# A change to a kernel

A Trainium2 kernel in Tile for eight cores. Each change is traced through the code before it is run; then its result is given, and at the end why.

## The inputs

From the reference program:

~~~python
kernel_name = 'mk_conv_attn_hybrid_d2_conv_nchw512_r2_37b21f'
~~~

The reference program's inputs, by name, type and shape, before any split over the cores:

~~~text
x: bfloat16 [16, 256, 32, 32]
L0_conv_Wq: bfloat16 [32, 256]
L0_conv_bq: bfloat16 [32]
L0_conv_Wk: bfloat16 [32, 256]
L0_conv_bk: bfloat16 [32]
L0_conv_Wv: bfloat16 [32, 256]
L0_conv_bv: bfloat16 [32]
L0_conv_Wo: bfloat16 [256, 32]
L0_conv_bo: bfloat16 [256]
L0_conv_gamma: bfloat16 [1]
L1_attn_K1_w: bfloat16 [256, 256]
L1_attn_K1_b: bfloat16 [256]
L1_attn_Q1_w: bfloat16 [256, 256]
L1_attn_K2_w: bfloat16 [256, 256]
L1_attn_K2_b: bfloat16 [256]
L1_attn_Q2_w: bfloat16 [256, 256]
L1_attn_V_w: bfloat16 [256, 256]
L1_attn_lambda_q1: bfloat16 [8, 1]
L1_attn_lambda_k1: bfloat16 [8, 1]
L1_attn_lambda_q2: bfloat16 [8, 1]
L1_attn_lambda_k2: bfloat16 [8, 1]
L1_attn_gn_w: bfloat16 [256]
L1_attn_gn_b: bfloat16 [256]
L1_attn_out_w: bfloat16 [256, 256]
L1_attn_out_b: bfloat16 [256]
L1_ffn_router: bfloat16 [256, 8]
L1_ffn_shared_gate: bfloat16 [256, 128]
L1_ffn_shared_up: bfloat16 [256, 128]
L1_ffn_shared_down: bfloat16 [128, 256]
L1_ffn_W_gate: bfloat16 [8, 256, 128]
L1_ffn_W_up: bfloat16 [8, 256, 128]
L1_ffn_W_down: bfloat16 [8, 128, 256]
~~~

## The kernel

This version passes the check below. Parts that the changes do not touch are left out, as marked.

~~~python
import concourse.bass as bass
from concourse import mybir
from concourse.kernels.custom_comms.operand import get_peer_info
from concourse.libnrt import PhysicalAddress
from concourse.replica_groups import logical_to_physical_core_id
BF = mybir.dt.bfloat16
F32 = mybir.dt.float32
I32 = mybir.dt.int32
AF = mybir.ActivationFunctionType
ALU = mybir.AluOpType
AX = mybir.AxisListType
NB = 2
C = 256
N = 1024
H = 8
E = 8
SCALE = 1.0 / (32.0 ** 0.5)
def input_shard_spec():
    return {"x": (("core_a", "core_b", "hbm"), None, None, None)}
def kernel(tc, ins, outs):
    nc = tc.nc
    out = outs[0]
    V, S, G, T, D = nc.vector, nc.scalar, nc.gpsimd, nc.tensor, nc.sync
    from contextlib import ExitStack
    with ExitStack() as ctx:
        ctx.enter_context(nc.allow_low_precision(reason="bf16 activations"))
        W = ctx.enter_context(tc.tile_pool(name="w", bufs=1))
# ... lines 28 to 34 stand in the diff
        cnt[0] += 1
        return f"{s}{cnt[0]}"
    def wt(shape, dt=BF, name="w"):
        n = nm(name)
        return W.tile(shape, dt, name=n, tag=n)
    def psS():
        return P.tile([128, 1024], F32, name=nm("pS"), tag="S", bufs=3)
    fl = {"i": 0, "o": None, "hold": None}
    def psF():
        fl["i"] = fl["i"] ^ 1 if fl["o"] is None else fl["o"] ^ 1
        return P.tile([128, 512], F32, name=nm("pF"), tag=f"F{fl['i']}", bufs=1)[:]
    def psO():
        fl["o"] = (fl["i"] if fl["hold"] is None else fl["hold"]) ^ 1
        return P.tile([128, 512], F32, name=nm("pO"), tag=f"F{fl['o']}", bufs=1)
    def pieces(ps_fn, start=0, width=512):
        n = 512
        for c in range(0, width, n):
# ... lines 52 to 64 stand in the diff
    bk4 = wt([128, 1])
    nc.scalar.dma_start(out=bk4[:], in_=ins["L0_conv_bk"].rearrange("(c o z) -> c o z", o=1, z=1).to_broadcast([32, 4, 1]))
    bq_b = wt([128, 32])
    D.dma_start(out=bq_b[:], in_=row_bcast(ins["L0_conv_bq"], 32))
    wv_ext = wt([32, 257])
    D.dma_start(out=wv_ext[:, 0:256], in_=ins["L0_conv_Wv"][:, :])
    D.dma_start(out=wv_ext[:, 256:257], in_=ins["L0_conv_bv"].rearrange("(c o) -> c o", o=1))
    wo_n = wt([128, 2, 32])
    D.dma_start(out=wo_n[:], in_=ins["L0_conv_Wo"].rearrange("(m p) c -> p m c", p=128))
    gam = wt([128, 1])
    nc.scalar.dma_start(out=gam[:], in_=row_bcast(ins["L0_conv_gamma"], 1))
    bo_c = wt([128, 2])
    D.dma_start(out=bo_c[:], in_=ins["L0_conv_bo"].rearrange("(m p) -> p m", p=128))
    def col2(name):
        t = wt([128, 2])
        D.dma_start(out=t[:], in_=ins[name].rearrange("(m p) -> p m", p=128))
# ... lines 81 to 84 left out
        D.dma_start(out=t[:], in_=ins[f"L1_attn_{n}_w"].rearrange("(m p) c -> p m c", p=128))
# ... lines 86 to 88 left out
    kb = {"K1": col2("L1_attn_K1_b")}
# ... lines 90 to 96 left out
        D.dma_start(out=lam_in[:, i, :], in_=row_bcast(ins["L1_attn_lambda_" + n].rearrange("a b -> (a b)"), 8))
    xt1 = wt([128, 2, N], name="x")
    D.dma_start(out=xt1[:], in_=xsrc[1])
    x_sb.append(xt1)
    gnw, gnb, outb = col2("L1_attn_gn_w"), col2("L1_attn_gn_b"), col2("L1_attn_out_b")
    rout = wt([128, 2, 8])
    D.dma_start(out=rout[:], in_=ins["L1_ffn_router"].rearrange("(k p) e -> p k e", p=128))
# ... lines 104 to 106 left out
    for t, nsh, nex in ((wg, "gate", "W_gate"), (wu, "up", "W_up")):
        D.dma_start(out=t[:, 0, :, :], in_=ins["L1_ffn_shared_" + nsh].rearrange("(k p) h -> p k h", p=128))
        D.dma_start(out=t[:, 1:9, :, :].rearrange("p e k h -> p (e k) h"), in_=ins["L1_ffn_" + nex].rearrange("e (k p) h -> p (e k) h", p=128))
    D.dma_start(out=wd[:, 0, :], in_=ins["L1_ffn_shared_down"][:, :])
    D.dma_start(out=wd[:, 1:9, :], in_=ins["L1_ffn_W_down"].rearrange("e h c -> h e c"))
    ident = wt([128, 128], name="ident")
    G.memset(ident[:], 0.0)
    G.affine_select(out=ident[:], in_=ident[:], compare_op=ALU.not_equal, fill=1.0, base=0,
                    pattern=[[-1, 128]], channel_multiplier=1)
    cen = wt([128, 2, 256], name="cen")
    V.memset(cen[:], -1.0 / 256)
    for k in range(2):
        V.tensor_scalar(cen[:, k, 128 * k:128 * k + 128], ident[:], -1.0 / 256, None, ALU.add)
    eye2 = wt([128, 2, 256], name="eye2")
# ... lines 121 to 128 stand in the diff
    V.memset(grp[:], 0.0)
    for i in range(2):
        V.memset(grp[64 * i:64 * i + 64, 64 * i:64 * i + 64], 1.0 / 64)
    vone = []
    for b in range(NB):
# ... lines 134 to 200 stand in the diff
        yi = small([128, n], I32, name="rsi")
        V.tensor_scalar(yi[:], v[:].bitcast(I32), 1, None, ALU.logical_shift_right)
        V.tensor_scalar(yi[:], yi[:], -1.0, float(0x5F3759DF), ALU.mult, ALU.add)
        y = yi[:].bitcast(F32)
        for it in range(2):
            t = small([128, n], name="rst")
            V.tensor_tensor(t[:], y, y, ALU.mult)
            V.scalar_tensor_tensor(t[:], v[:], -0.5, t[:], ALU.mult, ALU.mult)
            y2 = small([128, n], name="rsy")
            V.scalar_tensor_tensor(y2[:], t[:], 1.5, y, ALU.add, ALU.mult)
            y = y2[:]
        return y
    def tmp4(name):
# ... lines 214 to 220 stand in the diff
                G.tensor_tensor(sq[:, m, sl], tcen[:, m, sl], tcen[:, m, sl], ALU.mult)
            else:
                S.activation(sq[:, m, sl], tcen[:, m, sl], AF.Square)
        def inv_std(hs):
            n = 4 * len(hs)
            ps = ps_fn()
            for j in range(n):
                for k in range(2):
                    c = 512 * hs[0] + 128 * j
                    T.matmul(ps[:, j:j + 1], sq[:, k, c:c + 128], ones_col[:], start=(j == 0 and k == 0), stop=(j == n - 1 and k == 1), skip_group_check=True)
            r = rsqrt(ps[:, 0:n], n, 1e-5, None)
            hi = small([128, n], BF, name="rhi")
            V.tensor_copy(hi[:], r)
            lo = small([128, n], BF, name="rlo")
            V.tensor_tensor(lo[:], r, hi[:], ALU.subtract)
            return r, hi, lo
        def scale(hf, hi, lo, j0):
            for pb, sl in pieces(ps_fn, 512 * hf):
                n = (sl.stop - sl.start) // 128
                for j in range(n):
                    o = pb[:, 128 * j:128 * j + 128]
                    jj = sl.start // 128 - j0 + j
                    T.matmul(o, hi[:, jj:jj + 1].to_broadcast([128, 128]), ident[:], start=True, stop=False, skip_group_check=True)
                    T.matmul(o, lo[:, jj:jj + 1].to_broadcast([128, 128]), ident[:], start=False, stop=True, skip_group_check=True)
                for m in range(2):
                    V.tensor_tensor(dst[:, m, sl], tcen[:, m, sl], pb, ALU.mult)
        if fill:
            for hf in range(2):
# ... lines 249 to 254 stand in the diff
            for hf in range(2):
# ... lines 256 to 269 stand in the diff
        pk = ps_fn()
        for rr in range(4):
            for k in range(2):
                T.matmul(pk[:, 0:256], wkpad[:, k, rr, :], x[:, k, 256 * rr:256 * rr + 256], start=(rr == 0 and k == 0), stop=(rr == 3 and k == 1))
        kt = A2.tile([128, 8, 32], F32, name=nm("kt"), tag="kt")
        V.tensor_scalar(kt[:].rearrange("p j d -> p (j d)"), pk[:, 0:256], bk4[:, 0:1], None, ALU.add)
        yield 1.3
        pq = ps_fn()
        for j in range(8):
            for k in range(2):
                lhs = x[:, k, :].rearrange("p (h j) -> p h j", j=8)[:, :, j]
                T.matmul(pq[:, 32 * j:32 * j + 32], lhs, wqkvT[:, k, 0:32], start=(k == 0), stop=(k == 1))
        qt = A2.tile([128, 8, 32], F32, name=nm("qt"), tag="qt")
        V.tensor_tensor(qt[:], pq[:, 0:256].rearrange("p (j d) -> p j d", j=8), bq_b[:].rearrange("p (o d) -> p o d", o=1).to_broadcast([128, 8, 32]), ALU.add)
# ... lines 284 to 295 left out
        at = small([32, 32], F32, name="l0at")
# ... lines 297 to 299 left out
        m1l = A2.tile([32, 256], BF, name=nm("m1l"), tag="m1l")
        pm = ps_fn()
        T.matmul(pm[0:32, 0:256], at[:], wv32[:, 0:256], start=True, stop=True)
        V.tensor_scalar(m1[:, 0:256], pm[0:32, 0:256], gam[0:32, 0:1], None, ALU.mult)
        V.scalar_tensor_tensor(m1l[:], pm[0:32, 0:256], gam[0:32, 0:1], m1[:, 0:256], ALU.mult, ALU.subtract)
        pm = ps_fn()
        T.matmul(pm[0:32, 0:1], at[:], wv32[:, 256:257], start=True, stop=True)
        V.tensor_scalar(m1[:, 256:257], pm[0:32, 0:1], gam[0:32, 0:1], None, ALU.mult)
        yield 2.4
        wc = A2.tile([128, 2, 256], BF, name=nm("weffc"), tag="weffc", bufs=1)
        wcl = A2.tile([128, 2, 256], BF, name=nm("weffl"), tag="weffl", bufs=1)
        wp = A2.tile([128, 2, 256], BF, name=nm("weff"), tag="weff")
        for k in range(2):
            ks = slice(128 * k, 128 * k + 128)
            po_ = ps_fn()[:, 0:256]
            T.matmul(po_, m1[:, ks], woTc[:], start=True, stop=False)
            T.matmul(po_, m1l[:, ks], woTc[:], start=False, stop=False)
            T.matmul(po_, m1[:, ks], woTl[:], start=False, stop=False)
# ... lines 318 to 324 stand in the diff
        beff = A2.tile([128, 2], F32, name=nm("beff"), tag="beff")
        V.tensor_tensor(beff[:], pb[:, 0:2], gbo[:], ALU.add)
        pb = ps_fn()
        for m in range(2):
            T.matmul(pb[:, m:m + 1], woTc[:, 128 * m:128 * m + 128], m1[:, 256:257], start=True, stop=True)
        beffc = small([128, 2], name="beffc")
# ... lines 331 to 336 stand in the diff
                for pc, sl in pieces(ps_fn, 512 * hf):
                    fl["hold"] = fl["i"]
                    for wi, w_ in enumerate((wc, wcl)):
                        for k in range(2):
                            T.matmul(pc, w_[:, k, ms], x[:, k, sl], start=(wi == 0 and k == 0), stop=(wi == 1 and k == 1))
                        if wi == 0 and ps_fn is psF:
                            yield 0.0
                    fl["hold"] = None
                    V.tensor_scalar(tcn[:, m, sl], pc, beffc[:, m:m + 1], None, ALU.add)
# ... lines 346 to 399 stand in the diff
    for n in ("K1", "K2"):
        t = wt([128, 2], F32)
        V.tensor_copy(t[:], kb[n][:])
        kb32[n] = t
    def attn(b):
        qk, v = st[b]["qk"], vone[b]
        o = A2.tile([128, 8, C], BF, name=nm("o"), tag="o")
        st[b]["o"] = o
        units = [(hg, qc, s, kp) for hg in range(2) for qc in range(4) for s in range(2) for kp in range(4)]
        live = {}
        def scores(u):
# ... lines 411 to 413 left out
            yield (b, "K" + n, hg, kp // 2)
            qq, kk = (qk["Q1"], qk["K1"]) if s == 0 else (qk["Q2"], qk["K2"])
            ps = [psS(), psS()]
# ... lines 417 to 428 left out
        def av(u):
# ... lines 430 to 436 left out
            for h in range(4):
                for k2 in range(2):
                    for qt in range(2):
                        first = kp == 0 and h == 0 and k2 == 0 and qt == 0
# ... lines 441 to 475 left out
    def stage_gn(b, k, ps_fn):
        o = st[b]["o"]
        if k == 0:
            st[b].update(oT=A2.tile([128, 2, N], BF, name=nm("oT"), tag="oT"), wA=A2.tile([128, 2, 256], BF, name=nm("wA"), tag="wA"),
# ... lines 480 to 493 left out
        ex = small([128, 2], name="bex")
# ... lines 495 to 513 left out
    def stage_post(b, ps_fn):
        oT, wA, wAc, bc = (st[b][n] for n in ("oT", "wA", "wAc", "bc"))
        pb = ps_fn()
        for m in range(2):
            for k in range(2):
                T.matmul(pb[:, m:m + 1], outTc[:, k, 128 * m:128 * m + 128], bc[:, k:k + 1], start=(k == 0), stop=(k == 1))
        biasc = A2.tile([128, 2], F32, name=nm("biasc"), tag="biasc")
        V.tensor_tensor(biasc[:], pb[:, 0:2], outbc[:], ALU.add)
        pb = ps_fn()
        for m in range(2):
            for k in range(2):
                T.matmul(pb[:, m:m + 1], wT["out"][:, k, 128 * m:128 * m + 128], bc[:, k:k + 1], start=(k == 0), stop=(k == 1))
        bias = A2.tile([128, 2], F32, name=nm("bias"), tag="bias")
        V.tensor_tensor(bias[:], pb[:, 0:2], outb32[:], ALU.add)
        yield 1.2
        btot = A2.tile([128, 2], F32, name=nm("btot"), tag="btot")
# ... lines 530 to 535 stand in the diff
                    for k in range(2):
# ... lines 537 to 573 stand in the diff
        yout[2 * b + hf] = yo
        for m in range(2):
            ms = slice(128 * m, 128 * m + 128)
            for py, sl in pieces(ps_fn, 512 * hf):
                fl["hold"] = fl["i"]
                for k in range(2):
                    T.matmul(py, wp[:, k, ms], x[:, k, sl], start=(k == 0), stop=False)
                for k in range(2):
# ... lines 582 to 588 stand in the diff
                yield 0.0
    def halves(ap):
        return ap.rearrange("p (q c) -> p q c", q=2)
    def bcast_cw(b, ps_fn):
        cw = st[b]["cw"]
        cwT = A2.tile([8, N], BF, name=nm("cwT"), tag="cwT", bufs=1)
        for hf in range(2):
            for pc, sl in pieces(ps_fn, 512 * hf):
                for c in range(sl.start, sl.stop, 128):
                    T.matmul(pc[0:8, c - sl.start:c - sl.start + 128], cw[:, c // 128, :], ident[:], start=True, stop=True)
                V.tensor_copy(cwT[:, sl], pc[0:8, :])
            D.dma_start(out=cwd[b, hf], in_=cwT[:, 512 * hf:512 * hf + 512])
            yield 1.0
    def load_cb(b, hf, whole=False):
        r = []
        for q in range(2):
            cb = A2.tile([128, 4, 512], BF, name=nm("cb"), tag="tmp4", bufs=3)
# ... lines 606 to 608 left out
    def stage_ffn_fill(b, ps_fn, ship):
        xn2 = st[b]["xn2"]
        yield from bcast_cw(b, ps_fn)
        for hf in range(2):
            sl = slice(512 * hf, 512 * hf + 512)
            cb = load_cb(b, hf)
            hh = A2.tile([128, 2, 9, 256], BF, name=nm("hh"), tag="hh", bufs=1)
            for e in range(9):
                g = A2.tile([128, 512], BF, name=nm("g"), tag="g", bufs=3)
                for pg, cs in pieces(ps_fn, 512 * hf):
                    for k in range(2):
                        T.matmul(pg, wg[:, e, k, :], xn2[:, k, cs], start=(k == 0), stop=(k == 1))
                    V.tensor_copy(g[:, cs.start - 512 * hf:cs.stop - 512 * hf], pg)
                th = A2.tile([128, 512], F32, name=nm("th"), tag="th", bufs=2)
                S.activation(th[:], g[:], AF.Tanh, scale=0.5)
                yield 0.0
                gu = A2.tile([128, 512], BF, name=nm("gu"), tag="gu", bufs=2)
                for pu, cs in pieces(ps_fn, 512 * hf):
                    for k in range(2):
                        T.matmul(pu, wu[:, e, k, :], xn2[:, k, cs], start=(k == 0), stop=(k == 1))
                    rl = slice(cs.start - 512 * hf, cs.stop - 512 * hf)
                    V.scalar_tensor_tensor(gu[:, rl], g[:, rl], 0.5, pu, ALU.mult, ALU.mult)
                if e == 0:
                    V.scalar_tensor_tensor(hh[:, :, e, :], halves(th[:]), 1.0, halves(gu[:]), ALU.add, ALU.mult)
                else:
                    gt = A2.tile([128, 512], BF, name=nm("gt"), tag="gt", bufs=2)
                    V.scalar_tensor_tensor(gt[:], th[:], 1.0, gu[:], ALU.add, ALU.mult)
                    G.tensor_tensor(hh[:, :, e, :], halves(gt[:]), halves(cb[e - 1]), ALU.mult)
                yield 0.0
            yield from ffn_out(b, hf, hh, ps_fn)
            for qh in range(2):
                ship(2 * b + hf, qh, yout[2 * b + hf])
            yield 0.0
    def stage_ffn_tail(b, ship):
        xn2 = st[b]["xn2"]
        x, oT, wA, wp, btot = (x_sb[b],) + tuple(st[b][k] for k in ("oT", "wA", "weff", "btot"))
# ... lines 645 to 648 left out
        def gates(q, es):
            sl = slice(256 * q, 256 * q + 256)
            hf, rl = q // 2, slice(256 * (q % 2), 256 * (q % 2) + 256)
            hh[q] = hall[:, q % 2]
            for e in range(es.start, es.stop, 2):
                n = min(2, es.stop - e)
                p = psS()[:].rearrange("p (z e q) -> p z e q", z=2, e=2)
                for z, w_ in enumerate((wg, wu)):
                    for i in range(n):
                        for k in range(2):
                            T.matmul(p[:, z, i, :], w_[:, e + i, k, :], xn2[:, k, sl], start=(k == 0), stop=(k == 1))
                g = A2.tile([128, 2, 256], BF, name=nm("g"), tag="g", bufs=3)
                S.activation(g[:, 0:n, :], p[:, 0, 0:n, :], AF.Silu)
                hv = hh[q][:, e:e + n, :]
                V.tensor_tensor(hv, g[:, 0:n, :], p[:, 1, 0:n, :], ALU.mult)
        def weigh(q):
            hf, rl = q // 2, slice(256 * (q % 2), 256 * (q % 2) + 256)
            for i in range(2):
                hv = hh[q][:, 1 + 4 * i:5 + 4 * i, :]
                V.tensor_tensor(hv, hv, cbs[hf][i][:, :, rl], ALU.mult)
        def outs_(q):
            sl = slice(256 * q, 256 * q + 256)
            hf, rl = q // 2, slice(256 * (q % 2), 256 * (q % 2) + 256)
            py = psF()
            for m in range(2):
                ms = slice(128 * m, 128 * m + 128)
                p = py[:, 256 * m:256 * m + 256]
                for k in range(2):
                    T.matmul(p, wp[:, k, ms], x[:, k, sl], start=(k == 0), stop=False)
                for k in range(2):
                    T.matmul(p, wA[:, k, ms], oT[:, k, sl], start=False, stop=False)
# ... lines 680 to 686 stand in the diff
            cbs[hf] = load_cb(b, hf, True)
        gates(0, range(6, 9))
        for q in range(4):
            if q < 3:
                gates(q + 1, range(0, 4))
            weigh(q)
            outs_(q)
            ship(2 * b + q // 2, q % 2, yo[q // 2])
            if q < 3:
                gates(q + 1, range(4, 9))
    yout = {}
    cwd = nc.dram_tensor("cwd", [NB, 2, 8, 512], BF)
    recv = nc.dram_tensor("recv", [4, 2, 8, 128, 2, 256], BF)
    zt = wt([128, 512])
    G.memset(zt[:], 0.0)
    def zero_recv():
        for blk in range(4):
            for r in range(1, 8):
                G.dma_start(out=recv[blk, :, r].rearrange("q p m c -> p q (m c)"), in_=zt[:].rearrange("p (o c) -> p o c", o=1).to_broadcast([128, 2, 512]))
                yield
    outv = out.rearrange("(r b) (m p) (f h) w -> b f m p r (h w)", b=2, m=2, f=2)
    def send(cc, sem, blk, qh, yo):
        cs = slice(256 * qh, 256 * qh + 256)
        for arm in tc.SwitchCoreId([mybir.EngineType.Pool], n=128):
            base = arm.logical - arm.logical % 8
            r = arm.logical % 8
            if r == 0:
                tot = 0
                for q in range(1, 8):
                    src = PhysicalAddress.from_phys(logical_to_physical_core_id(base + q, arm.node_id_4), node_id=arm.node_id_4)
                    tot += bin(peer_mask(src, arm.pa)).count("1")
                cc.wait_entry_barrier(synchronizes=[])
                cc.wait_inc(sem, tot, acquire=[recv[blk, qh, 1:8]])
            else:
                dst = PhysicalAddress.from_phys(logical_to_physical_core_id(base, arm.node_id_4), node_id=arm.node_id_4)
                cc.remote_dma(recv[blk, qh, r], yo[:, qh], remote_sem=sem,
                              pid=dst.pnc, routing_id=dst.rid, dma_engine_mask=peer_mask(arm.pa, dst))
    def store(blk, qh, yo):
        b, hf = blk // 2, blk % 2
# ... lines 726 to 729 left out
    def chain(*gs):
        for g in gs:
            yield from g()
    def run(*gens):
        gens = list(gens)
        while gens:
            for g in list(gens):
                try:
                    next(g)
                except StopIteration:
                    gens.remove(g)
    class Fill:
        def __init__(self, gen):
            self.gen = gen
            self.t, self.at, self.acc = 0.0, 0.0, 0.0
            self.over = False
        def step(self):
            try:
                lat = next(self.gen)
            except StopIteration:
                self.over = True
                return
            self.at = self.t + (lat or 0.0)
# ... lines 753 to 760 stand in the diff
                assert not self.over, key
                self.step()
    def weave(main, fill, side=iter(())):
        for what in main:
            if isinstance(what, tuple):
                fill.need(what)
            else:
                fill.offer(what)
                next(side, None)
    def after(what, gen):
# ... lines 771 to 804 stand in the diff
    cms = []
    def open_cc():
        cm = tc.collective(replica_groups=[list(range(8))], shared_outs=[recv[:]], sems=8)
        cms.append(cm)
        cms.append(cm.__enter__())
        yield 0.0
    def ship(blk, qh, yo):
# ... lines 812 to 828 stand in the diff
    return get_peer_info(src, dst).peer_dma_mask
~~~

## The check

Each version is built for the chip and then run in the instruction-level simulator with its race detector on. The run must end, and the outputs must be finite and agree with the reference within bounds. A version can fail by a data race, a semaphore race, a deadlock, NaN or inf, wrong values, a read of memory that it has not written, or a refusal by the build. The simulator fills memory that was never written with NaN and refuses most reads of bytes that still belong to an earlier tile. Tile gives a tile its slot at its first write; tiles of one tag take their slots in the order in which the code first writes them, while other ready work may be reordered; a deadlock over slots is found when the kernel is built.

## Change 1, to the kernel above

~~~diff
--- before.py
+++ after.py
@@ -28,7 +28,9 @@
         A1 = ctx.enter_context(tc.tile_pool(name="act1", bufs=1))
         A2 = ctx.enter_context(tc.tile_pool(name="act2", bufs=2))
         P = ctx.enter_context(tc.tile_pool(name="ps", bufs=1, space=bass.MemoryType.PSUM))
-        body(tc, nc, ins, out, W, A1, A2, P, V, S, G, T, D)
+        ET = mybir.EngineType
+        with tc.manual_schedule(engines={ET.PE, ET.Activation, ET.DVE, ET.Pool}):
+            body(tc, nc, ins, out, W, A1, A2, P, V, S, G, T, D)
 def body(tc, nc, ins, out, W, A1, A2, P, V, S, G, T, D):
     cnt = [0]
     def nm(s):
@@ -52,13 +54,13 @@
             yield ps_fn()[:, 0:n], slice(start + c, start + c + n)
     xs = ins["x"]
     x_sb = []
-    wqkv = wt([96, 256])
+    wqk = wt([64, 256])
     xt0 = wt([128, 2, N], name="x")
     xsrc = [xs[b].rearrange("(k p) h w -> p k (h w)", p=128) for b in range(NB)]
-    for k in range(2):
-        (D if k == 0 else nc.scalar).dma_start(out=xt0[:, k, :], in_=xsrc[0][:, k, :])
-    for i, n in enumerate(("Wq", "Wk", "Wv")):
-        (nc.scalar if i % 2 else D).dma_start(out=wqkv[32 * i:32 * i + 32, :], in_=ins["L0_conv_" + n][:, :])
+    nc.scalar.dma_start(out=wqk[0:32, :], in_=ins["L0_conv_Wq"][:, :])
+    D.dma_start(out=wqk[32:64, :], in_=ins["L0_conv_Wk"][:, :])
+    D.dma_start(out=xt0[:, 0, :], in_=xsrc[0][:, 0, :])
+    nc.scalar.dma_start(out=xt0[:, 1, :], in_=xsrc[0][:, 1, :])
     x_sb.append(xt0)
     def row_bcast(ap, n):
         return ap.rearrange("(o c) -> o c", o=1).to_broadcast([128, n])
@@ -121,8 +123,6 @@
     V.memset(eye2[:], 0.0)
     for k in range(2):
         V.tensor_copy(eye2[:, k, 128 * k:128 * k + 128], ident[:])
-    cen32 = wt([128, 2, 256], F32, name="cen32")
-    V.tensor_copy(cen32[:], cen[:])
     ones_col = wt([128, 1], name="ones_col")
     V.memset(ones_col[:], 1.0 / 256)
     grp = wt([128, 128], F32, name="grp")
@@ -134,67 +134,81 @@
         v = wt([128, 8, H, 33], name="v")
         G.memset(v[:, :, :, 32:33], 1.0)
         vone.append(v)
+    dm = wt([128, 512], name="dm")
+    V.memset(dm[:], 0.0)
+    wtile = {}
+    def warm(n):
+        if "t" not in wtile:
+            wtile["t"] = P.tile([128, 512], F32, name=nm("pW"), tag="F1", bufs=1)
+        for _ in range(n):
+            T.matmul(wtile["t"][:], dm[:, 0:128], dm[:], start=True, stop=True)
+    warm(9)
     pt = P.tile([128, 2048], BF, name="ptw", tag="S", bufs=3)
-    wqkvT = wt([128, 2, 96], name="wqkvT")
+    wqkvT = wt([128, 2, 64], name="wqkvT")
     for k in range(2):
-        T.transpose(pt[:, 128 * k:128 * k + 96], wqkv[:, 128 * k:128 * k + 128], ident[0:96, 0:96])
-    V.tensor_copy(wqkvT[:], pt[:, 0:256].rearrange("p (k c) -> p k c", k=2)[:, :, 0:96])
-    wkpad = wt([128, 2, 4, 128], name="wkpad")
-    V.memset(wkpad[:], 0.0)
-    for rr in range(4):
-        V.tensor_copy(wkpad[:, :, rr, :].rearrange("p k (c r) -> p k c r", r=4)[:, :, :, rr], wqkvT[:, :, 32:64])
+        T.transpose(pt[:, 128 * k:128 * k + 64], wqk[:, 128 * k:128 * k + 128], ident[0:64, 0:64])
+    wkp = wt([128, 2, 516], name="wkpad")
+    V.memset(wkp[:], 0.0)
+    V.tensor_copy(wqkvT[:], pt[:, 0:256].rearrange("p (k c) -> p k c", k=2)[:, :, 0:64])
+    for k in range(2):
+        V.tensor_copy(wkp[:, k, :].rearrange("p (r z) -> p r z", z=129)[:, :, 0:128].rearrange("p r (c f) -> p r c f", f=4)[:, :, :, 0],
+                      wqkvT[:, k, 32:64].rearrange("p (o c) -> p o c", o=1).to_broadcast([128, 4, 32]))
+    wkpad = wkp[:, :, 0:512].rearrange("p k (r c) -> p k r c", r=4)
+    warm(3)
     woT = wt([32, 2, 128], name="woT")
-    for m in range(2):
-        T.transpose(pt[0:32, 1024 + 128 * m:1024 + 128 * m + 128], wo_n[:, m, :], ident[:])
-    V.tensor_copy(woT[:], pt[0:32, 1024:1280].rearrange("p (m c) -> p m c", m=2))
     woTf = woT[:].rearrange("p m c -> p (m c)")
     womean = wt([32, 1], F32)
-    V.tensor_reduce(womean[:], woTf, axis=AX.X, op=ALU.add)
-    V.tensor_scalar(womean[:], womean[:], 1.0 / 256, None, ALU.mult)
     woTc = wt([32, 256], name="woTc")
-    V.tensor_scalar(woTc[:], woTf, womean[:, 0:1], None, ALU.subtract)
     woTl = wt([32, 256], name="woTl")
-    V.scalar_tensor_tensor(woTl[:], woTf, womean[:, 0:1], woTc[:], ALU.subtract, ALU.subtract)
     wv32 = wt([32, 257], F32, name="wv32")
-    V.tensor_copy(wv32[:], wv_ext[:])
+    def prep_wo():
+        pt = P.tile([128, 2048], BF, name="ptwo", tag="S", bufs=3)
+        for m in range(2):
+            T.transpose(pt[0:32, 128 * m:128 * m + 128], wo_n[:, m, :], ident[:])
+        V.tensor_copy(woT[:], pt[0:32, 0:256].rearrange("p (m c) -> p m c", m=2))
+        V.tensor_copy(wv32[:], wv_ext[:])
+        V.tensor_reduce(womean[:], woTf, axis=AX.X, op=ALU.add)
+        V.tensor_scalar(womean[:], womean[:], 1.0 / 256, None, ALU.mult)
+        V.tensor_scalar(woTc[:], woTf, womean[:, 0:1], None, ALU.subtract)
+        V.scalar_tensor_tensor(woTl[:], woTf, womean[:, 0:1], woTc[:], ALU.subtract, ALU.subtract)
     wT = {}
     outTc = wt([128, 2, 256], name="outTc")
     neglam = wt([128, 8], F32)
     outb32 = wt([128, 2], F32)
     def prep():
         for n in ("Q1", "K1", "V", "Q2", "K2", "out"):
-            pt = P.tile([128, 2048], BF, name="ptw" + n, tag="S", bufs=3)
+            pt = psF().bitcast(BF) if n == "out" else psS()[:].bitcast(BF)
             for m in range(2):
                 for k in range(2):
                     T.transpose(pt[:, 256 * k + 128 * m:256 * k + 128 * m + 128], wn[n][:, m, 128 * k:128 * k + 128], ident[:])
             t = wt([128, 2, 256], name="wT" + n)
-            S.copy(t[:], pt[:, 0:512].rearrange("p (k c) -> p k c", k=2))
+            (V.tensor_copy if n == "out" else S.copy)(t[:], pt[:, 0:512].rearrange("p (k c) -> p k c", k=2))
             wT[n] = t
             yield
-        wom = wt([128, 2], F32)
-        V.tensor_reduce(wom[:], wT["out"][:], axis=AX.X, op=ALU.add)
-        V.tensor_scalar(wom[:], wom[:], 1.0 / 256, None, ALU.mult)
-        for k in range(2):
-            V.tensor_scalar(outTc[:, k, :], wT["out"][:, k, :], wom[:, k:k + 1], None, ALU.subtract)
+    def prep_lambda():
         l2 = wt([128, 2, 8], F32)
         lv = lam_in[:].rearrange("p (a b) h -> p a b h", b=2)
         V.tensor_tensor(l2[:], lv[:, :, 0, :], lv[:, :, 1, :], ALU.mult)
         S.activation(l2[:], l2[:], AF.Exp)
         V.tensor_tensor(neglam[:], l2[:, 1, :], l2[:, 0, :], ALU.subtract)
         V.tensor_scalar(neglam[:], neglam[:], -0.2, None, ALU.add)
+    def prep_out():
+        wom = wt([128, 2], F32)
+        V.tensor_reduce(wom[:], wT["out"][:], axis=AX.X, op=ALU.add)
+        V.tensor_scalar(wom[:], wom[:], 1.0 / 256, None, ALU.mult)
+        for k in range(2):
+            V.tensor_scalar(outTc[:, k, :], wT["out"][:, k, :], wom[:, k:k + 1], None, ALU.subtract)
         V.tensor_copy(outb32[:], outb[:])
-        V.tensor_copy(outbc[:], center_cols(outb32, psS)[:])
-        yield
+        V.tensor_copy(outbc[:], center_cols(outb, psF))
+        yield 0.0
     def small(shape, dt=F32, name="sm"):
         return A2.tile(shape, dt, name=nm(name), tag=name + "_" + "_".join(map(str, shape)) + str(dt), bufs=4)
-    def center_cols(col32, ps_fn):
+    def center_cols(col, ps_fn):
         ps = ps_fn()
         for m in range(2):
             for k in range(2):
-                T.matmul(ps[:, m:m + 1], cen32[:, k, 128 * m:128 * m + 128], col32[:, k:k + 1], start=(k == 0), stop=(k == 1))
-        r = small([128, 2], name="cc")
-        V.tensor_copy(r[:], ps[:, 0:2])
-        return r
+                T.matmul(ps[:, m:m + 1], cen[:, k, 128 * m:128 * m + 128], col[:, k:k + 1], start=(k == 0), stop=(k == 1))
+        return ps[:, 0:2]
     def rsqrt(v_in, n, eps, extra):
         v = small([128, n], name="rs")
         V.tensor_scalar(v[:], v_in, eps, None, ALU.add)
@@ -214,7 +228,7 @@
         return A2.tile([128, 2, N], BF, name=nm(name), tag="tmp4", bufs=3)
     def ln_apply(tcen, dst, ps_fn, out):
         fill = ps_fn is psF
-        sq = tmp4("sq")
+        sq = None if "sq" in out else tmp4("sq")
         def square(hf, m):
             sl = slice(512 * hf, 512 * hf + 512)
             if fill:
@@ -249,6 +263,9 @@
                 for m in range(2):
                     square(hf, m)
             yield 5.4
+        if fill or "sq" in out:
+            if "sq" in out:
+                sq = out["sq"]
             r, hi, lo = inv_std((0, 1))
             out["r"] = [r[:, 0:4], r[:, 4:8]]
             yield 3.6
@@ -256,14 +273,19 @@
                 scale(hf, hi, lo, 0)
                 yield 0.4
         else:
-            out["r"] = []
-            for hf in range(2):
-                for m in range(2):
-                    square(hf, m)
-                r, hi, lo = inv_std((hf,))
-                out["r"].append(r)
-                scale(hf, hi, lo, 4 * hf)
-                yield
+            for m in range(2):
+                square(0, m)
+            r, hi, lo = inv_std((0,))
+            yield
+            for m in range(2):
+                square(1, m)
+            scale(0, hi, lo, 0)
+            yield
+            r, hi, lo = inv_std((1,))
+            ps_fn = psF
+            yield 3.0
+            scale(1, hi, lo, 4)
+            yield 0.4
     st = [dict() for _ in range(NB)]
     def stage_l0(b, ps_fn):
         x = x_sb[b]
@@ -318,7 +340,7 @@
             T.matmul(po_, ident[:], cen[:, k, :], start=False, stop=True)
             V.tensor_copy(wc[:, k, :], po_)
             V.tensor_tensor(wcl[:, k, :], po_, wc[:, k, :], ALU.subtract)
-        yield 2.0
+            yield 0.3
         pb = ps_fn()
         for m in range(2):
             T.matmul(pb[:, m:m + 1], woT[:, m, :], m1[:, 256:257], start=True, stop=True)
@@ -331,6 +353,7 @@
         V.tensor_tensor(beffc[:], pb[:, 0:2], gboc[:], ALU.add)
         yield 1.6
         tcn = A2.tile([128, 2, N], F32, name=nm("tcen"), tag="tcen")
+        st[b].update(beff=beff, tcen=tcn)
         for hf in range(2):
             for m in range(2):
                 ms = slice(128 * m, 128 * m + 128)
@@ -346,54 +369,65 @@
                     yield 0.0
         for k in range(2):
             ks = slice(128 * k, 128 * k + 128)
-            pe = ps_fn()[:, 0:256]
+            pe = psF()[:, 0:256]
             T.matmul(pe, m1[:, ks], woTf, start=True, stop=False)
             T.matmul(pe, ident[:], eye2[:, k, :], start=False, stop=True)
             V.tensor_copy(wp[:, k, :], pe)
-        st[b].update(weff=wp, beff=beff, tcen=tcn)
+        st[b].update(weff=wp)
         yield 1.4
     def stage_proj(b, ps_fn):
         xn = tmp4("xn")
-        yield from ln_apply(st[b]["tcen"], xn, ps_fn, {})
         qk = {}
         for n in ("Q1", "K1", "Q2", "K2"):
             qk[n] = A2.tile([128, 2, N], BF, name=nm(n), tag="p" + n)
         v = vone[b]
         st[b].update(qk=qk)
-        i = 0
-        ps_fn = yield "ln"
-        order = [("Q1", 0, 0), ("K1", 0, 0), ("K1", 0, 1), ("V", 0), ("V", 1), ("V", 2), ("V", 3), ("Q2", 0, 0), ("K2", 0, 0), ("K2", 0, 1),
+        ln = ln_apply(st[b]["tcen"], xn, ps_fn, {})
+        order = [("K1", 0, 1), ("Q2", 0, 0), ("K2", 0, 0), ("V", 0), ("V", 1), ("V", 2), ("V", 3), ("K2", 0, 1),
                  ("Q1", 0, 1), ("Q2", 0, 1), ("Q1", 1, 0), ("K1", 1, 0), ("K1", 1, 1), ("Q2", 1, 0), ("K2", 1, 0), ("K2", 1, 1), ("Q1", 1, 1), ("Q2", 1, 1)]
+        first = [("Q1", 0, 0), ("K1", 0, 0)]
+        if ps_fn is psF:
+            yield from ln
+            order = first + order
+        else:
+            next(ln)
+            yield
+            next(ln)
+            for item in first:
+                one(b, item, xn, ps_fn)
+            yield
+            yield from ln
         for item in order:
-            n = item[0]
-            if n == "V":
-                for jj in range(2):
-                    j = 2 * item[1] + jj
-                    pp = ps_fn()[:, 0:256]
-                    for k in range(2):
-                        T.matmul(pp, xn[:, k, 128 * j:128 * j + 128], wT["V"][:, k, :], start=(k == 0), stop=(k == 1))
-                    V.tensor_copy(v[:, j, :, 0:32], pp.rearrange("p (h d) -> p h d", h=H))
-            else:
-                _, m, hf = item
-                t = qk[n]
-                i += 1
-                for pp, sl in pieces(ps_fn, 512 * hf):
-                    for k in range(2):
-                        T.matmul(pp, wT[n][:, k, 128 * m:128 * m + 128], xn[:, k, sl], start=(k == 0), stop=(k == 1))
-                    if ps_fn is not psF and i % 2:
-                        if n[0] == "K":
-                            S.activation(t[:, m, sl], pp, AF.Identity, bias=kb32[n][:, m:m + 1])
-                        else:
-                            S.copy(t[:, m, sl], pp)
-                    elif n[0] == "K":
-                        V.tensor_scalar(t[:, m, sl], pp, kb[n][:, m:m + 1], None, ALU.add)
+            one(b, item, xn, psF)
+            yield 0.0
+    def one(b, item, xn, ps_fn):
+        qk, v = st[b]["qk"], vone[b]
+        n = item[0]
+        if n == "V":
+            for jj in range(2):
+                j = 2 * item[1] + jj
+                pp = ps_fn()[:, 0:256]
+                for k in range(2):
+                    T.matmul(pp, xn[:, k, 128 * j:128 * j + 128], wT["V"][:, k, :], start=(k == 0), stop=(k == 1))
+                V.tensor_copy(v[:, j, :, 0:32], pp.rearrange("p (h d) -> p h d", h=H))
+        else:
+            _, m, hf = item
+            t = qk[n]
+            for pp, sl in pieces(ps_fn, 512 * hf):
+                for k in range(2):
+                    T.matmul(pp, wT[n][:, k, 128 * m:128 * m + 128], xn[:, k, sl], start=(k == 0), stop=(k == 1))
+                if ps_fn is not psF:
+                    if n[0] == "K":
+                        S.activation(t[:, m, sl], pp, AF.Identity, bias=kb32[n][:, m:m + 1])
                     else:
-                        V.tensor_copy(t[:, m, sl], pp)
-            ready.add((b,) + item)
-            ps_fn = (yield 0.0) or ps_fn
+                        S.copy(t[:, m, sl], pp)
+                elif n[0] == "K":
+                    V.tensor_scalar(t[:, m, sl], pp, kb[n][:, m:m + 1], None, ALU.add)
+                else:
+                    V.tensor_copy(t[:, m, sl], pp)
+        ready.add((b,) + item)
     ready = set()
     gbo = wt([128, 2], F32)
-    V.tensor_scalar(gbo[:], bo_c[:], gam[:, 0:1], None, ALU.mult)
     gboc = wt([128, 2], F32)
     outbc = wt([128, 2], F32)
     kb32 = {}
@@ -530,6 +564,10 @@
         V.tensor_tensor(btot[:], bias[:], st[b]["beff"][:], ALU.add)
         tcn = st[b]["tcen"]
         thi, tlo = tmp4("thi"), tmp4("tlo")
+        info = {}
+        tail = ps_fn is not psF
+        if tail:
+            info["sq"] = tmp4("sq")
         for hf in range(2):
             for m in range(2):
                 for py, sl in pieces(ps_fn, 512 * hf):
@@ -537,37 +575,67 @@
                         T.matmul(py, wAc[:, k, 128 * m:128 * m + 128], oT[:, k, sl], start=(k == 0), stop=(k == 1))
                     V.scalar_tensor_tensor(tcn[:, m, sl], py, biasc[:, m:m + 1], tcn[:, m, sl], ALU.add, ALU.add)
                 sl = slice(512 * hf, 512 * hf + 512)
-                (V.tensor_copy if ps_fn is psF else S.copy)(thi[:, m, sl], tcn[:, m, sl])
-                G.tensor_tensor(tlo[:, m, sl], tcn[:, m, sl], thi[:, m, sl], ALU.subtract)
+                if tail:
+                    S.activation(info["sq"][:, m, sl], tcn[:, m, sl], AF.Square)
+                else:
+                    V.tensor_copy(thi[:, m, sl], tcn[:, m, sl])
+                    G.tensor_tensor(tlo[:, m, sl], tcn[:, m, sl], thi[:, m, sl], ALU.subtract)
                 yield 0.3
         xn2 = A2.tile([128, 2, N], BF, name=nm("xn2"), tag="xn2", bufs=1)
-        info = {}
-        yield from ln_apply(tcn, xn2, ps_fn, info)
-        pr = ps_fn()
-        for j in range(8):
-            for i_, t_ in enumerate((thi, tlo)):
-                for k in range(2):
-                    T.matmul(pr[:, 8 * j:8 * j + 8], t_[:, k, 128 * j:128 * j + 128], rout[:, k, :], start=(i_ == 0 and k == 0), stop=(i_ == 1 and k == 1))
-        lg = small([128, 8, 8], name="lg")
-        for hf in range(2):
-            V.tensor_tensor(lg[:, 4 * hf:4 * hf + 4, :], pr[:, 32 * hf:32 * hf + 32].rearrange("p (j e) -> p j e", e=8),
-                            info["r"][hf].rearrange("p (j o) -> p j o", o=1).to_broadcast([128, 4, 8]), ALU.mult)
-        top = small([128, 8, 8], name="top")
-        for j in range(8):
-            V.max(top[:, j, :], lg[:, j, :])
-        ex = small([128, 8, 8], name="rex")
-        V.tensor_tensor(ex[:], lg[:], top[:, :, 0:1].to_broadcast([128, 8, 8]), ALU.subtract)
-        S.activation(ex[:], ex[:], AF.Exp)
-        den = small([128, 8], name="rden")
-        V.tensor_reduce(den[:], ex[:], axis=AX.X, op=ALU.add)
-        V.reciprocal(den[:], den[:])
-        sel = small([128, 8, 8], name="rsel")
-        V.tensor_tensor(sel[:], lg[:], top[:, :, 1:2].to_broadcast([128, 8, 8]), ALU.is_ge)
-        V.tensor_tensor(ex[:], ex[:], sel[:], ALU.mult)
-        cw = A2.tile([128, 8, 8], BF, name=nm("cw"), tag="cw")
-        V.tensor_tensor(cw[:], ex[:], den[:].rearrange("p (j o) -> p j o", o=1).to_broadcast([128, 8, 8]), ALU.mult)
-        st[b].update(btot=btot, xn2=xn2, cw=cw)
-        yield 3.5
+        ln = ln_apply(tcn, xn2, ps_fn, info)
+        if tail:
+            warm(4)
+            next(ln)
+            for hf in range(2):
+                for m in range(2):
+                    sl = slice(512 * hf, 512 * hf + 512)
+                    S.copy(thi[:, m, sl], tcn[:, m, sl])
+                    G.tensor_tensor(tlo[:, m, sl], tcn[:, m, sl], thi[:, m, sl], ALU.subtract)
+            warm(6)
+        else:
+            yield from ln
+        st[b].update(btot=btot, xn2=xn2)
+        def router():
+            lg = small([128, 8, 8], name="lg")
+            top = small([128, 8, 8], name="top")
+            pr = ps_fn()
+            for j in range(8):
+                for i_, t_ in enumerate((thi, tlo)):
+                    for k in range(2):
+                        T.matmul(pr[:, 8 * j:8 * j + 8], t_[:, k, 128 * j:128 * j + 128], rout[:, k, :], start=(j == 0 and i_ == 0 and k == 0),
+                                 stop=(j == 7 and i_ == 1 and k == 1), skip_group_check=True)
+                if j == 3 and not tail:
+                    fl["hold"] = fl["i"]
+                    yield 0.0
+                    fl["hold"] = None
+            for hf in range(2):
+                V.tensor_tensor(lg[:, 4 * hf:4 * hf + 4, :], pr[:, 32 * hf:32 * hf + 32].rearrange("p (j e) -> p j e", e=8),
+                                info["r"][hf].rearrange("p (j o) -> p j o", o=1).to_broadcast([128, 4, 8]), ALU.mult)
+            for j in range(8):
+                V.max(top[:, j, :], lg[:, j, :])
+            ex = small([128, 8, 8], name="rex")
+            V.tensor_tensor(ex[:], lg[:], top[:, :, 0:1].to_broadcast([128, 8, 8]), ALU.subtract)
+            S.activation(ex[:], ex[:], AF.Exp)
+            yield 1.0
+            den = small([128, 8], name="rden")
+            V.tensor_reduce(den[:], ex[:], axis=AX.X, op=ALU.add)
+            V.reciprocal(den[:], den[:])
+            sel = small([128, 8, 8], name="rsel")
+            V.tensor_tensor(sel[:], lg[:], top[:, :, 1:2].to_broadcast([128, 8, 8]), ALU.is_ge)
+            V.tensor_tensor(ex[:], ex[:], sel[:], ALU.mult)
+            cw = A2.tile([128, 8, 8], BF, name=nm("cw"), tag="cw")
+            V.tensor_tensor(cw[:], ex[:], den[:].rearrange("p (j o) -> p j o", o=1).to_broadcast([128, 8, 8]), ALU.mult)
+            st[b].update(cw=cw)
+            yield 2.0
+        if not tail:
+            yield from router()
+            return
+        next(ln)
+        rt = router()
+        next(rt)
+        next(ln)
+        st[b]["router"] = rt
+        yield
     def ffn_out(b, hf, hh, ps_fn):
         x, oT, wA, wp, btot = (x_sb[b],) + tuple(st[b][k] for k in ("oT", "wA", "weff", "btot"))
         yo = A2.tile([128, 2, 2, 256], BF, name=nm("yo"), tag="yo", bufs=3)
@@ -582,7 +650,7 @@
                     T.matmul(py, wA[:, k, ms], oT[:, k, sl], start=False, stop=False)
                 for e in range(9):
                     T.matmul(py, wd[:, e, ms], hh[:, :, e, :], start=False, stop=(e == 8))
-                    if ps_fn is psF and e % 4 == 0 and e < 8:
+                    if ps_fn is psF and e % 2 == 0 and e < 8:
                         yield 0.0
                 fl["hold"] = None
                 V.tensor_scalar(yo[:, :, m, :], py.rearrange("p (q c) -> p q c", q=2), btot[:, m:m + 1], None, ALU.add)
@@ -680,7 +748,9 @@
                 for e in range(9):
                     T.matmul(p, wd[:, e, ms], hh[q][:, e, :], start=False, stop=(e == 8))
                 V.tensor_scalar(yo[hf][:, q % 2, m, :], p, btot[:, m:m + 1], None, ALU.add)
-        gates(0, range(0, 6))
+        gates(0, range(0, 4))
+        run(st[b]["router"])
+        gates(0, range(4, 6))
         for _ in bcast_cw(b, psF):
             pass
         for hf in range(2):
@@ -753,8 +823,8 @@
         def offer(self, pe):
             self.t += 0.92
             self.acc = min(self.acc + pe, 1.1)
-            if self.acc >= 0.55 and self.at <= self.t + 0.1 and not self.over:
-                self.acc -= 0.55
+            if self.acc >= 0.62 and self.at <= self.t + 0.1 and not self.over:
+                self.acc -= 0.62
                 self.step()
         def need(self, key):
             while key not in ready:
@@ -771,34 +841,40 @@
         while what not in ready:
             yield 1.0
         yield from gen()
-    V.tensor_copy(gboc[:], center_cols(gbo, psS)[:])
     l0 = stage_l0(0, psS)
-    run(l0, prep())
+    pr = prep()
+    next(l0)
+    next(l0)
+    prep_wo()
+    next(pr)
+    next(pr)
+    next(l0)
+    next(pr)
+    V.tensor_scalar(gbo[:], bo_c[:], gam[:, 0:1], None, ALU.mult)
+    V.tensor_scalar(gboc[:], center_cols(bo_c, psS), gam[:, 0:1], None, ALU.mult)
+    warm(3)
+    next(l0)
+    next(pr)
+    warm(3)
+    next(l0)
+    next(l0)
+    next(pr)
+    next(l0)
+    for _ in range(3):
+        next(l0)
+    prep_lambda()
     proj0 = stage_proj(0, psS)
-    while next(proj0) != "ln":
-        pass
-    proj0.send(psS)
-    for _ in range(3):
-        next(proj0)
+    next(proj0)
+    next(l0)
+    next(proj0)
     def rest0():
-        v = proj0.send(psF)
-        while True:
+        for v in proj0:
             yield v
-            try:
-                v = next(proj0)
-            except StopIteration:
-                return
-    def fill_proj(b):
-        g = stage_proj(b, psF)
-        v = next(g)
-        while True:
-            if v == "ln":
-                v = g.send(psF)
+        for _ in pr:
+            yield 0.0
+        yield from prep_out()
+        for v in l0:
             yield v
-            try:
-                v = next(g)
-            except StopIteration:
-                return
     def mark(b, g):
         yield from g
         ready.add((b, "end"))
@@ -812,17 +888,23 @@
         cc = cms[1]
         send(cc, cc.sems[2 * blk + qh], blk, qh, yo)
         store(blk, qh, yo)
-    ET = mybir.EngineType
-    with tc.manual_schedule(engines={ET.PE, ET.Activation, ET.DVE, ET.Pool}):
-        fill = Fill(chain(rest0, lambda: stage_l0(1, psF), lambda: fill_proj(1), lambda: after((0, "end"), open_cc),
-                          lambda: stage_gn(0, 0, psF), lambda: stage_gn(0, 1, psF), lambda: stage_post(0, psF),
-                          lambda: stage_ffn_fill(0, psF, ship),
-                          lambda: stage_gn(1, 0, psF), lambda: stage_gn(1, 1, psF)))
-        weave(mark(0, attn(0)), fill, zero_recv())
-        weave(mark(1, attn(1)), fill)
-        while not fill.over:
-            fill.step()
+    fill = Fill(chain(rest0, lambda: stage_l0(1, psF), lambda: stage_proj(1, psF), lambda: after((0, "end"), open_cc),
+                      lambda: stage_gn(0, 0, psF), lambda: stage_gn(0, 1, psF), lambda: stage_post(0, psF),
+                      lambda: stage_ffn_fill(0, psF, ship),
+                      lambda: stage_gn(1, 0, psF), lambda: stage_gn(1, 1, psF)))
+    wtile.clear()
+    weave(mark(0, attn(0)), fill, zero_recv())
+    weave(mark(1, attn(1)), fill)
+    wtile.clear()
+    while fl["hold"] is not None:
+        fill.step()
+    fl["o"] = 1
+    while not fill.over:
+        fill.step()
+        warm(3)
     run(stage_post(1, psS))
+    wtile.clear()
+    fl["o"] = None
     stage_ffn_tail(1, ship)
     cms[0].__exit__(None, None, None)
 def peer_mask(src, dst):
~~~

### Trace

1. Hunks in order.
 - `manual_schedule` now wraps all of `body`.
 - `wqkv` [96,256] becomes `wqk` [64,256], and the input DMAs are reordered.
 - `cen32` is removed.
 - `dm`, `wtile` and `warm` are added, with a PSUM tile on tag F1. `wkpad` is rebuilt over `wkp` [128,2,516]. `prep_wo`, `prep_lambda` and `prep_out` are split off, and `prep` takes psS and psF tiles.
 - `center_cols` returns PSUM.
 - `ln_apply` accepts a ready `sq` (tag tmp4) and reorders its halves.
 - `stage_l0` gains yields, publishes `tcen` early and uses psF for `pe`.
 - `stage_proj` is split, with the projection in `one`.
 - `stage_post` gets a tail path and a `router` generator.
 - `ffn_out` yields more often. The ffn tail runs the router between gates. The fill threshold is 0.62.
 - The driver is unrolled by hand with `next`, and `warm` runs at the end.

2. Wrapping `body`: the four engines now follow code order, so each value must be emitted before its reader. The collective was entered inside the scheduled block and left outside it; now both are inside. On a receiving core the Pool waits in `send` hold up later Pool work such as `tlo`. The senders need nothing from those later instructions, so this costs time and closes no cycle.

3. `wqk`: rows 0:32 are Wq and 32:64 are Wk. The transpose input [64,128] with `ident[0:64, 0:64]` gives [128,64] at columns 0 and 128. The copy takes 0:64 of each 128. Printed readers use `wqkvT[:, k, 0:32]` and 32:64; V comes from `wv32`. It fits.

4. `wkp` index: view `z=129`, 0:128, f index 0, gives element 129r + 4c = 128r + (4c + r). That is the old `wkpad[:, k, r, 4c+r]`. The last, r=3 and c=31, is 511, below 512. The memset precedes the copies on Vector and fills the rest. The broadcast source is [128,4,32], matching the output.

5. `warm`: does the F1 tile live past another F1 tile? Tag F1 has one buffer, so under the fixed PE order a warm call on the old tile after a psF or psO on F1 would wait for ever. Before `wtile.clear()` the calls are `prep_wo` (tag S), five `next(pr)` (Q1, K1, V, Q2, K2, all psS), `center_cols(bo_c, psS)`, `stage_l0(0, psS)` and two `next(proj0)`. `pe = psF()` sits after the convolution loop. If one hidden yield made the last `next(l0)` reach it, psF would take F1 after the final `warm(3)`, and no warm call follows. Either way the old tile's last access is already emitted.

6. Second warm tile: `fl["o"] = 1` forces psF to i=0, so fill tiles use F0 while warm holds F1. Could an open psF tile sit on F1 then? The loop `while fl["hold"] is not None: fill.step()` drains any held accumulation first. Printed tiles open across a yield (conv, `ffn_out`, `router`) all set hold. The interior of `stage_gn` is left out. `stage_post(1, psS)` draws no psF and reuses the warm tile; `wtile.clear()` and `fl["o"] = None` follow before the tail's psF.

7. Does the hand-driven l0 emit things in time? Printed yields are 1.3, those in left-out lines, 2.4, 0.3 twice, 1.6, then four conv yields. `next(l0)` counts: two, `prep_wo`, a third, the gbo/gboc writes, a fourth, two, one, three, `next(proj0)`, and one more. With two hidden yields, the fourth reaches 2.4, the seventh 1.6, calls eight to ten the first three conv pieces, and the eleventh conv (1,1). `next(proj0)` then squares half 0 (both pieces written), and the second squares half 1 after conv (1,1). With one hidden yield everything is earlier by one: `wv32` is read at the third call at the earliest, still after `prep_wo`; `woTc` at the fourth, after it too; `gboc` later. The lines holding those yields are left out; the sequence fits naturally with one or two.

8. `tcen`: `st[b].update(beff=beff, tcen=tcn)` runs at call eight, before `stage_proj(0)` starts. `weff` is published when `rest0` drains l0, before `ffn_out`.

9. `prep` in `rest0`: `for _ in pr` emits "out" with psF bitcast to 1024 bf16, of which 512 are used. `prep_out` then reads `wT["out"]` and writes `outTc`, `outb32`, `outbc`, all before `stage_post(0)`. `neglam` is written by `prep_lambda` before attention.

10. `ln_apply` for proj0: the third stage runs `inv_std((1,))` while `ps_fn` is still psS, then sets psF for `scale(1)`. That psS tile is emitted amid attention, with three slots: two scores tiles plus this one, and `rsqrt` reads it at once. No later release blocks it. Ready keys: `("Q1",0,0)` and `("K1",0,0)` are added before the weave, and the other keys come from `rest0` on demand.

11. tmp4: proj uses `sq`, then `xn`; the tail uses `sq`, `thi`, `tlo`, exactly three. `sq` ends at `inv_std((0, 1))`, emitted by the first `next(ln)`, and `thi`/`tlo` end with the router matmuls, emitted by `next(rt)`. The cb tiles come afterwards.

12. Router accumulation: one start on the first of 32 matmuls. The Trainium skill's PSUM page says the first clears the bank's bits and later unflagged matmuls overwrite clear columns and add to set ones. Each group of 8 columns is written four times, so it sums rightly. While it is held across a yield, psO takes the other bank. `info["r"]` is set before the router in both paths; for the tail, `next(ln)` precedes it.

13. Tail order: `run(st[b]["router"])` writes `cw` before `bcast_cw` reads `st[b]["cw"]`. `xn2` is complete after the third `next(ln)`, before `gates`.

14. `center_cols`: bf16 `cen` times bf16 `bo_c`, with 255/256 exact in bf16. Scaling by gamma afterwards is algebraically equal. Vector reads one PSUM tensor and an SBUF scalar, which is legal. Space falls: 2048 bytes of `cen32` leave, 1024 of `dm` come in. Banks remain 6 + 2.

15. Weighing: no fault follows from the printed lines. The riskiest access is the warm tile on F1 sharing a single slot; the `fl["hold"]` loop with `fl["o"] = 1` and the clear before the first weave close it. What remains uncertain is the unseen yields of `stage_l0` and the interior of `stage_gn`. The forecast is that the check passes, with a slot deadlock the likeliest alternative.

Verdict before the run: it passes the check (chance of passing: 80 in 100).

### Result

The version passed the check.

## Why change 1 passed

A near version deadlocked:

~~~text
concourse.bass_interp.DeadlockException: Deadlock detected!
Tile pW1008_5885 (needed by I-5886, InstMatmult from kernel.py::144) is waiting for a slot of tag 'F1' of pool 'ps' (bufs=1); all of that tag's slots are held by pF1004_5802.
If the tiles on a line above must be live at the same time, raise bufs= for their tag or give some of them another tag.
Core 0, ins I-5887, InstMatmult from kernel.py::144 deadlocked waiting for instruction I-5886, InstMatmult from kernel.py::144 to start in instruction I-5887
Core 0, ins I-5888, InstMatmult from kernel.py::144 deadlocked waiting for instruction I-5887, InstMatmult from kernel.py::144 to start in instruction I-5888
[cut]
~~~

From that version to this one:

~~~diff
--- before.py
+++ after.py
@@ -178,12 +178,13 @@
     def prep():
         for n in ("Q1", "K1", "V", "Q2", "K2", "out"):
-            pt = P.tile([128, 2048], BF, name="ptw" + n, tag="S", bufs=3)
+            pt = psF().bitcast(BF) if n == "out" else psS()[:].bitcast(BF)
             for m in range(2):
                 for k in range(2):
                     T.transpose(pt[:, 256 * k + 128 * m:256 * k + 128 * m + 128], wn[n][:, m, 128 * k:128 * k + 128], ident[:])
             t = wt([128, 2, 256], name="wT" + n)
-            S.copy(t[:], pt[:, 0:512].rearrange("p (k c) -> p k c", k=2))
+            (V.tensor_copy if n == "out" else S.copy)(t[:], pt[:, 0:512].rearrange("p (k c) -> p k c", k=2))
             wT[n] = t
             yield
+    def prep_lambda():
         l2 = wt([128, 2, 8], F32)
         lv = lam_in[:].rearrange("p (a b) h -> p a b h", b=2)
@@ -192,5 +193,4 @@
         V.tensor_tensor(neglam[:], l2[:, 1, :], l2[:, 0, :], ALU.subtract)
         V.tensor_scalar(neglam[:], neglam[:], -0.2, None, ALU.add)
-        yield
     def prep_out():
         wom = wt([128, 2], F32)
@@ -863,4 +863,5 @@
     for _ in range(3):
         next(l0)
+    prep_lambda()
     proj0 = stage_proj(0, psS)
     next(proj0)
@@ -896,4 +897,6 @@
     weave(mark(1, attn(1)), fill)
     wtile.clear()
+    while fl["hold"] is not None:
+        fill.step()
     fl["o"] = 1
     while not fill.over:
~~~

The place most easily broken is the single slot of tag F1, shared by psF, psO and the late warm-up tile. After the second weave `wtile` is empty, as it has been since the clear before the first weave, so the next `warm(3)` requests a new F1 tile. The fill generator may at that moment be paused inside an accumulation whose psF tile sits on F1: `ffn_out` and the non-tail `router` yield with `fl["hold"]` set.

With PE under `manual_schedule`, the warm matmuls would then precede the matmuls that finish that tile, while its slot frees only after them. The code and the message give the rule: with bufs=1 and PE's order fixed, a tile must have its last PE access emitted before PE first writes a later tile of the tag.

The near version lacks `while fl["hold"] is not None: fill.step()` and deadlocks so: `pW1008_5885` waits while `pF1004_5802` holds all F1 slots. The message does not say which stage opened pF1004; a tile paused in `ffn_out` is likely.

This version steps until no hold remains. Only then does `fl["o"] = 1` send every later psF to F0, since psF takes `fl["o"] ^ 1`. `run(stage_post(1, psS))` draws on tag S, and a further `wtile.clear()` plus `fl["o"] = None` precede the tail. The other differing lines, `prep` and `prep_lambda`, take one yield out of the fill and so can shift where it stands after the second weave, but they do not order an open F1 tile before the warm tile; only the hold loop does.

On a chip. No chip run of this version is shown, and a pass in the simulator leaves that open.

The trace in hindsight. The forecast was right. Step 6 decided it, naming both the hold loop and `fl["o"] = 1`; the near run shows the deadlock that the loop guards against.

Step 2 is too wide in "the Pool waits in `send` hold up later Pool work such as `tlo`": `cc.wait_inc` without block_collective only declares a count and holds no engine; later accesses to the acquired buffer wait for it. The conclusion of no cycle stands.

The recounted figures agree: eleven l0 steps, five prep steps before attention, index 511, 32 router matmuls, four per column group.

Step 7 assumed one or two hidden yields in `stage_l0`, and step 6 left the interior of `stage_gn` open. The pass settles both for the simulator, though not the exact yield count.

To carry over. When filler matmuls take a single-buffer PSUM tag beside a generator that pauses mid-accumulation, under a fixed engine order, check that any open tile of that tag is finished before the filler's first write and that later tiles are steered to the other tag.
